# A change to a kernel

A Trainium2 kernel in raw Bass. Each change is traced through the code before it is run; then its result is given, and at the end why.

## The inputs

From the reference program:

~~~python
kernel_name = 'mk_decoder_preln_d1_seqx_r8_8033e1'
~~~

The reference program's inputs, by name, type and shape:

~~~text
x: float32 [8, 256, 128]
ctx_1024: float32 [8, 1601, 128]
fside_BxS2_0: float32 [8, 1601]
L0_attn_WQ_w: float32 [128, 128]
L0_attn_WQ_b: float32 [128]
L0_attn_WK_w: float32 [128, 128]
L0_attn_WK_b: float32 [128]
L0_attn_WV_w: float32 [128, 128]
L0_attn_WV_b: float32 [128]
L0_attn_Wo_w: float32 [128, 128]
L0_attn_Wo_b: float32 [128]
L0_xattn_wq: float32 [128, 128]
L0_xattn_bq: float32 [128]
L0_xattn_wk: float32 [128, 128]
L0_xattn_bk: float32 [128]
L0_xattn_wv: float32 [128, 128]
L0_xattn_bv: float32 [128]
L0_xattn_wo: float32 [128, 128]
L0_xattn_bo: float32 [128]
L0_ffn_gate_w: float32 [8, 128]
L0_ffn_w_gate: float32 [8, 128, 256]
L0_ffn_w_up: float32 [8, 128, 256]
L0_ffn_w_down: float32 [8, 256, 128]
~~~

## The kernel

This version passes the check below. Parts that the changes do not touch are left out, as marked.

~~~python
from contextlib import ExitStack
import numpy as np
import concourse.bass as bass
from concourse import mybir
F32 = mybir.dt.float32
BF16 = mybir.dt.bfloat16
F32R = mybir.dt.float32r
ALU = mybir.AluOpType
ACT = mybir.ActivationFunctionType
AX = mybir.AxisListType
B, T, D, H = 8, 256, 128, 16
DK = D // H
S2 = 1601
E, F = 8, 256
N = B * T
P = 128
NT = N // P
TT = T // P
# ... lines 19 to 28 left out
VW = DK + 1
RW = 512
RC = S2 // RW
RT = S2 - RC * RW
K_PART = [1, 2, 1, 2, 1, 3]
Q_PART = [1, 1, 2, 2, 3, 1]
NPROD = len(K_PART)
PROWS = NPROD * DK
MP = 3
KROWS = MP + PROWS
HALF = P // 2
# ... lines 40 to 43 left out
CT = CK // P
def sems(nc, ctx, names):
    return [ctx.enter_context(nc.semaphore(n)) for n in names.split()]
class Context:
    STORES = NPROD + 1
    LOG_STEPS = 6
    def __init__(self, nc, ctx):
        def sb(name, shape, dt=F32):
            return ctx.enter_context(nc.sbuf_tensor("c_" + name, shape, dt))
# ... lines 53 to 99 left out
    def tensor_values(self, pe, filled, drained, use, bank, i, c):
        pe.wait_ge(drained, use - 2)
        for n, t in enumerate(range(CT * c, min(CT * (c + 1), KT))):
            m = P if t < KT - 1 else LAST
            mm = pe.matmul(bank[0:m, n * D:(n + 1) * D], self.cx[i][:, t * P:t * P + m], self.wv[:],
                           start=True, stop=True)
        mm.then_inc(filled, 1)
# ... lines 107 to 168 left out
class Stacks:
    def __init__(self, nc, ctx, tag, kb, qb):
        self.kb, self.qb = kb, qb
        self.stored = sems(nc, ctx, f"{tag}_stored0 {tag}_stored1")
        self.filled = ctx.enter_context(nc.semaphore(f"{tag}_filled"))
        self.loaded = sems(nc, ctx, " ".join(f"{tag}_load_in{i}" for i in range(len(kb))))
# ... lines 175 to 184 left out
    for which, sem, value in ready:
# ... lines 186 to 191 left out
def load_self_operands(sp, scr, stacks, b, s):
    toks = slice(b * T, (b + 1) * T) if isinstance(b, int) else bass.ds(b * T, T)
    sp.dma_start(stacks.kb[s][0:2 * PROWS, :, :],
                 scr["ks_self"][:, :, :, toks].rearrange("e r n t -> (e r) n t")).then_inc(stacks.loaded[s], 16)
    for par in range(2):
        sp.dma_start(stacks.qb[s][PROWS * par:PROWS * (par + 1), par, :, :],
                     scr["qs_self"][DK * par:DK * (par + 1), :, :, toks].rearrange("d r n t -> (d r) n t"))\
          .then_inc(stacks.loaded[s], 16)
def load_cross_keys(sp, scr, stacks, b, g):
    one = slice(b, b + 1) if isinstance(b, int) else bass.ds(b, 1)
    for par in range(2):
        sp.dma_start(stacks.kb[g][HALF * par:HALF * par + PROWS, :, :],
                     scr["ks"][one, DK * par:DK * (par + 1), :, 2 * g:2 * g + 2, :]
                     .rearrange("o d r j k -> (o d r) j k")).then_inc(stacks.loaded[g], 16)
        sp.dma_start(stacks.kb[g][HALF * par + PROWS:HALF * par + KROWS, :, :],
                     scr["lw"][one].rearrange("o m j k -> (o m) j k")).then_inc(stacks.loaded[g], 16)
def load_cross_queries(sp, scr, stacks, b, g):
    toks = slice(b * T, (b + 1) * T) if isinstance(b, int) else bass.ds(b * T, T)
    for par in range(2):
        sp.dma_start(stacks.qb[g][HALF * par:HALF * par + PROWS, :, :],
                     scr["qs"][DK * par:DK * (par + 1), :, 2 * g:2 * g + 2, toks]
                     .rearrange("d r n t -> (d r) n t")).then_inc(stacks.loaded[g], 16)
# ... lines 214 to 260 left out
def norm_tensor(pe, nm, xn, ident, bank2, c):
# ... lines 262 to 264 left out
    for t in range(CT):
        mm = pe.transpose(bank2[c % 2][:, t * P:(t + 1) * P], xn[:, CT * c + t, :], ident[:])
    mm.then_inc(nm.turned, 1)
PARTS = 4
class Queries:
    def __init__(self, nc, ctx, xn, xnT):
        def sb(name, shape, dt=F32):
            return ctx.enter_context(nc.sbuf_tensor("q_" + name, shape, dt))
        self.w, self.b, self.sb, self.bo = sb("w", [D, D]), sb("b", [D, 1]), sb("sb", [D, 1]), sb("bo", [P, D])
# ... lines 274 to 312 left out
    def vector_whole(self, dve, bank, c):
        if c > 0:
            dve.wait_ge(self.split, c * 4)
        return dve.tensor_scalar(self.whole, bank[:, T:2 * T], SCALE, self.sb[:], ALU.mult, ALU.add)
    def tensor_turn(self, pe, bank, c, ident):
        pe.wait_ge(self.ready, c * TT + TT)
        for n in range(TT):
            mm = pe.transpose(bank[:, T + n * P:T + (n + 1) * P], self.xn[:, n, :], ident[:])
# ... lines 321 to 333 left out
    def pool_split(self, pool, drained, use, stored, c):
        part = self.part[c % PARTS]
        if c >= PARTS:
            pool.wait_ge(stored, (c - PARTS + 1) * 16 * NPROD)
# ... lines 338 to 351 left out
def self_projection_stage(nc, io, scr, banks, x, xn, xnT, v_all, bo, U, stacks, operands, mask,
                          ident, identb, context, queries):
    with ExitStack() as ctx:
        def sb(name, shape, dt=F32):
            return ctx.enter_context(nc.sbuf_tensor("p_" + name, shape, dt))
# ... lines 357 to 372 left out
        with nc.Block() as block:
            @block.sync
            def _(sp):
# ... lines 376 to 393 left out
                sp.wait_ge(stacks.filled, stacks.fills)
                sp.wait_ge(stacks.stored[0], 16 * 2 * NPROD)
# ... lines 396 to 398 left out
            def _(pe):
                pe.wait_ge(cst_in, 16)
                norm_tensor(pe, nm, xn, ident, banks[5:7], 0)
                for c in range(NC):
# ... lines 403 to 414 left out
                    for t in range(CT):
                        mm = pe.matmul(banks[4][:, t * D:(t + 1) * D],
                                       xnT[:, c * CK + t * P:c * CK + (t + 1) * P], wv[:],
                                       start=True, stop=True)
                    mm.then_inc(proj, 1)
# ... lines 420 to 498 left out
def tensor_sums(pe, filled, evac, drained, use, bank, u, groups, ident, beside=None):
    pe.wait_ge(evac, groups)
    pe.wait_ge(drained, use - 2)
    for t in range(TT):
        mm = pe.transpose(bank[:, t * P:(t + 1) * P], u[:, t * P:(t + 1) * P], ident[:])
    if beside is not None:
        mm = beside(bank)
    mm.then_inc(filled, 1)
def tensor_turn(pe, filled, drained, use, last_sums, tiles, bank, y, ident):
    pe.wait_ge(drained, last_sums + 1)
    pe.wait_ge(drained, use - 2)
    for n, t in enumerate(tiles):
        mm = pe.transpose(bank[:, n * P:(n + 1) * P], y[:, t, :], ident[:])
    mm.then_inc(filled, 1)
def tensor_output(pe, filled, drained, use, turned, tiles, bank, yT, wo):
    pe.wait_ge(drained, turned + 1)
    pe.wait_ge(drained, use - 2)
    for n, t in enumerate(tiles):
        mm = pe.matmul(bank[:, n * D:(n + 1) * D], yT[:, t, :], wo[:], start=True, stop=True)
    mm.then_inc(filled, 1)
def vector_sums(dve, filled, normed, drained, use, group, g, bank, rec, y, beside=None):
# ... lines 520 to 534 left out
    part = x[:, TT * b + tiles[0]:TT * b + tiles[0] + n, :] if isinstance(b, int) else \
        x[:, bass.ds(b * TT + tiles[0], n), :]
    dve.wait_ge(filled, use + 1)
    dve.tensor_tensor(part, bank[:, 0:n * D].rearrange("p (t d) -> p t d", t=n), part, ALU.add)\
       .then_inc(drained, 1)
# ... lines 540 to 550 stand in the diff
        jobs.append(("sums", G - 1))
    if u in (2, 3) and not first:
        jobs.append((("turn", "output")[u - 2], range(TT)))
    if u in (3, 5, 7):
        jobs.append(("sums", (u - 3) // 2))
    if not last and 2 <= u <= 4:
        jobs += [("scores", a) for a in range(4 * (u - 2), 4 * (u - 1))]
    if u >= 5:
        jobs += [("context values", c) for c in ([0], [1, 2], [3])[u - 5]]
    if not last and u == 5:
        jobs.append(("maxima", 0))
    return jobs
# ... lines 563 to 568 stand in the diff
    if u == SU - 1 and b == B - 1:
        return "turn", B - 2
    return None
def self_attention_stage(nc, io, scr, ring, S4, U, x, v_all, bo, stacks, operands, mask, next_stacks,
                         ident, identb, context, queries):
    with ExitStack() as ctx:
        def sb(name, shape, dt=F32):
            return ctx.enter_context(nc.sbuf_tensor("s_" + name, shape, dt))
        kb, qb = stacks.kb, stacks.qb
# ... lines 578 to 591 left out
        m_in = [m0, m1]
        load_in = stacks.loaded
        values_in = sems(nc, ctx, "s_values_in0 s_values_in1")
        S = S4.rearrange("p (u c w) -> p u c w", u=2, c=2)
        MC = 2 * GJ * MP
# ... lines 597 to 603 stand in the diff
            def _(sp):
                def load_values(b, s):
                    vsrc = v_all[:, TT * b:TT * (b + 1)] if isinstance(b, int) else \
                        v_all[:, bass.ds(b * TT, TT)]
                    sp.dma_start(vv[s][:].rearrange("p t h v -> p (t h v)"),
                                 vsrc.rearrange("p t h v -> p (t h v)")).then_inc(values_in[s], 16)
                def maxima_rows(use, s):
                    sp.wait_ge(drained, use + 1)
                    for par in range(2):
                        row = 2 * PROWS + MP * par
                        sp.dma_start(qb[s][row:row + MP, par, :, :].rearrange("p j q -> p (j q)"),
                                     mrows[MC * par:MC * (par + 1), :]).then_inc(m_in[s], 16)
                load_values(0, 0)
                store_parts(sp, operands, N // 2, 1, stacks.stored, [(2, None, 0), (1, None, 0)])
                sp.dma_start(wo[:], io["swo"]).then_inc(wo_in, 16)
                load_self_operands(sp, scr, stacks, 1, 1)
                load_values(1, 1)
                maxima_rows(SA, 0)
                sp.wait_ge(stacks.stored[1], 16 * 2 * NPROD)
                def batch(b, s, half, first, last):
                    if not first and not last:
                        sp.wait_ge(scored, SU * b)
                        load_self_operands(sp, scr, stacks, b + 1, 1 - s)
# ... lines 627 to 637 stand in the diff
                        context.store(sp, scr, b - 1, 1 - s, drained, base(b, False))
                    if b >= 3:
                        queries.store(sp, scr, q_stored, b - 3)
                    if b == 4:
                        context.store_log(sp, scr)
                    if last:
                        load_cross_keys(sp, scr, next_stacks, 0, 1)
                        load_cross_queries(sp, scr, next_stacks, 0, 1)
                    n = base(b, first)
                    for u in range(SU):
                        for kind, a in self_ring(u, first, last):
                            if kind == "maxima":
                                maxima_rows(n, 1 - s)
                            n = n + 1
                over_pairs(batch)
                queries.store(sp, scr, q_stored, B - 3)
            @block.tensor
            def _(pe):
                def scores_rows(use, r, s, a, wait):
                    par, qt, gj, cnt = self_banks()[a]
                    if wait:
                        pe.wait_ge(drained, use - 2)
                    keys = (qt + 1) * P
                    rows = slice(0, 2 * PROWS)
                    for n in range(cnt):
                        pe.matmul(ring[r][:, n * keys:(n + 1) * keys],
                                  qb[s][rows, par, gj + n, qt * P:(qt + 1) * P],
                                  kb[s][rows, gj + n, 0:keys],
                                  start=(n == 0), stop=False, skip_group_check=True)
                    out = ring[r][:].rearrange("p (n k) -> p n k", n=cnt)[:, :, qt * P:keys]
                    pe.matmul(out, identb[:], mask[:, 0, 0:cnt, :], start=False, stop=True,
                              skip_group_check=True).then_inc(filled, 1)
                def turn_maxima(use, r, nsplit):
                    pe.wait_ge(msplit, nsplit)
                    pe.wait_ge(drained, use - 2)
                    pe.transpose(ring[r][:].bitcast(BF16)[0:2 * MC, 0:P],
                                 mparts[:].rearrange("p c m n -> p (c m n)"), identb[:])\
                      .then_inc(filled, 1)
                def values(n, u, s, gn):
# ... lines 677 to 680 left out
                    for par in range(2):
                        for j in range(2):
                            t, w = 2 * j + par, T - kt * P
                            mm = pe.matmul(U[32 * t:32 * t + VW, kt * P:T],
                                           vv[s][:, kt, 4 * g + t, :],
                                           probs[:, u % 4, j, par * w:(par + 1) * w],
                                           start=(kt == 0), stop=(kt == 1), skip_group_check=True)
                    mm.then_inc(valued, 1)
                pe.wait_ge(load_in[0], 16 * NL)
                for a in range(SA):
                    scores_rows(a, a % 3, 0, a, a >= 3)
                turn_maxima(SA, SA % 3, 4)
                pe.wait_ge(context.w_in, 16 * 4)
                for c in range(CH):
                    context.tensor_keys(pe, filled, drained, SA + 1 + c, ring[(SA + 1 + c) % 3], 0, 0, c)
                def batch(b, s, half, first, last):
                    n0, rb = b * SU, (SA + 1 + CH if first else SA + 1 + SRING - 3)
                    use, k = base(b, first), 0
                    for u in range(SU):
# ... lines 700 to 706 left out
                        rows = slice(0, 2 * (PROWS + MP))
                        for j in range(2):
                            pe.matmul(S[:, u % 2, j, 0:2 * w],
                                      kb[s][rows, 2 * g + j, kt * P:(kt + 1) * P],
                                      qb[s][rows, :, 2 * g + j, kt * P:T],
                                      start=True, stop=False, skip_group_check=True)
                            mm = pe.matmul(
                                S[:, u % 2, j, 0:2 * w].rearrange("p (c q) -> p c q", c=2)[:, :, 0:P],
                                identb[:], mask[:, 1, 0:2, :], start=False, stop=True,
                                skip_group_check=True)
                        mm.then_inc(scored, 1)
                        if u == 0 and not first:
                            values(n0 - 1, SU - 1, 1 - s, None)
                        for kind, a in self_ring(u, first, last):
                            r = (rb + k) % 3
                            if kind == "scores":
                                if a == 0:
                                    pe.wait_ge(load_in[1 - s], (half + (1 + s)) * 16 * NL)
# ... lines 725 to 730 stand in the diff
                                context.tensor_values(pe, filled, drained, use + k, ring[r], s, a)
                            elif kind == "sums":
                                beside = None
                                if u == 1:
                                    last_sums = use + k
                                side = query_step(b, u)
                                if side is not None and side[0] == "turn":
                                    q_turned = use + k
                                    def beside(bank):
                                        return queries.tensor_turn(pe, bank, side[1], ident)
                                elif side is not None:
                                    def beside(bank):
                                        return queries.tensor_project(pe, drained, q_turned, bank)
                                tensor_sums(pe, filled, evac, drained, use + k, ring[r], ub[a % 2],
                                            b * G + a + 1 - (G if u == 1 else 0), ident, beside)
                            elif kind == "turn":
# ... lines 747 to 758 left out
                values(B * SU - 1, SU - 1, 1, None)
                tensor_sums(pe, filled, evac, drained, AFTER, ring[AFTER % 3], ub[(G - 1) % 2], B * G, ident,
                            lambda bank: queries.tensor_project(pe, drained, AFTER - 2, bank))
                n = AFTER + 1
                tensor_turn(pe, filled, drained, n, AFTER, range(TT), ring[n % 3], y, ident)
                tensor_output(pe, filled, drained, n + 1, n, range(TT), ring[(n + 1) % 3], yT, wo)
            @block.scalar
            def _(act):
                def evacuate(group, gn, wait):
# ... lines 768 to 770 left out
                    act.copy(ub[group % 2][:], U[:, 0:T]).then_inc(evac, 1)
                def batch(b, s, half, first, last):
                    for u in range(SU):
                        n = b * SU + u
# ... lines 775 to 783 left out
                        if u == 2:
                            context.scalar_first(act, s, half, base(b, first) + (0 if first else 5), drained)
# ... lines 786 to 792 left out
            def _(pool):
# ... lines 794 to 809 left out
                for half in range(2):
                    pool.wait_ge(stacks.stored[half], 16 * 2 * NPROD)
                next_stacks.fill(pool, range(G - 1), 1.0)
                queries.pool_clear(pool)
                def batch(b, s, half, first, last):
                    context.pool_rest(pool, s, b, first)
                    n = base(b, first)
                    for u in range(SU):
                        for kind, a in self_ring(u, first, last):
                            if kind == "sums" and u == 3:
                                projected = n
                            n = n + 1
                            if kind == "scores" and a == SA - 1:
                                split(b + 1, n)
                    if first:
                        next_stacks.fill(pool, [G - 1], 1.0)
                    else:
                        queries.pool_root(pool, b - 1)
                    if b >= 2:
                        queries.pool_split(pool, drained, projected, q_stored, b - 2)
                    context.pool_third(pool, s, b)
                    if not first:
                        queries.pool_bias(pool, x, b - 1)
# ... lines 833 to 839 left out
                queries.pool_split(pool, drained, AFTER, q_stored, B - 2)
            @block.vector
            def _(dve):
                def row_max(use, r, a):
                    par, qt, gj, cnt = self_banks()[a]
                    dve.wait_ge(filled, use + 1)
                    out = nmax[:, par, :].rearrange("p (n q) -> p n q", q=TT)[:, gj:gj + cnt, qt]
                    dve.tensor_reduce(out, ring[r][:].rearrange("p (n k) -> p n k", n=cnt), AX.X,
                                      ALU.max, negate=True).then_inc(drained, 1)
                def maxima_out(use, r, s, half, wait):
                    dve.wait_ge(filled, use + 1)
                    if wait:
                        dve.wait_ge(m_in[s], (half + 1) * 32)
                    dve.tensor_copy(mrows[:], ring[r][:].bitcast(BF16)[0:2 * MC, 0:P])\
                       .then_inc(drained, 1)
                for a in range(SA):
                    row_max(a, a % 3, a)
                maxima_out(SA, SA % 3, 0, 0, False)
                for half in range(2):
                    dve.wait_ge(stacks.stored[half], 16 * 2 * NPROD)
                dve.wait_ge(context.w_in, 16 * 4)
                for c in range(CH):
                    context.vector_keys(dve, filled, drained, SA + 1 + c, ring[(SA + 1 + c) % 3], c, 0, True)
                def batch(b, s, half, first, last):
                    use, rb, k = base(b, first), (SA + 1 + CH if first else SA + 1 + SRING - 3), 0
                    for u in range(SU):
                        for kind, a in self_ring(u, first, last):
                            r = (rb + k) % 3
                            if kind == "scores":
# ... lines 869 to 874 stand in the diff
                                context.vector_values(dve, filled, drained, use + k, ring[r], s, half, a)
                            elif kind == "sums":
                                beside = None
                                side = query_step(b, u)
                                if side is not None and side[0] == "turn":
                                    def beside(bank):
                                        return queries.vector_turned(dve, bank)
                                elif side is not None:
                                    def beside(bank):
                                        return queries.vector_whole(dve, bank, side[1])
# ... lines 885 to 887 left out
                            elif kind == "turn":
# ... lines 889 to 893 left out
                        if u == 5 and not first:
                            dve.wait_ge(drained, done)
                            queries.vector_stats(dve, x, b - 1)
                        if u == 6 and not first:
                            queries.vector_norm(dve, x, b - 1)
                dve.wait_ge(biased, 1)
                queries.vector_scale(dve)
                over_pairs(batch)
                vector_sums(dve, filled, normed, drained, AFTER, B * G - 1, G - 1, ring[AFTER % 3],
                            rec[(G - 1) % 2], y, lambda bank: queries.vector_whole(dve, bank, B - 2))
                n = AFTER + 1
                vector_turn(dve, filled, drained, n, range(TT), ring[n % 3], yT)
                vector_output(dve, filled, drained, n + 1, range(TT), ring[(n + 1) % 3], x, B - 1)
XA = 2 * 2 * TT * RC + 2
NG = B * G
EARLY = 8
TURNS = [(3, 0), (3, 5), (3, 8)]
def cross_banks():
    return [(j, qt, c, par) for j in range(2) for qt in range(TT) for c in range(RC) for par in range(2)] + \
           [(None, None, RC, par) for par in range(2)]
def first_scores(tile):
    one, total = EARLY + 3 * KT, (G + 1) * XA
    return EARLY + 3 * tile if tile <= KT else one + (total - one) * (tile - KT) // ((G - 1) * KT)
def cross_ring(g, kt, first, last):
    jobs = []
    if first:
        jobs += [("scores", (n % XA, 1 + n // XA - g))
                 for n in range(first_scores(g * KT + kt), first_scores(g * KT + kt + 1))]
    elif not (last and g >= G - 2):
        jobs += [("scores", (a, 2)) for a in range(XA * kt // KT, XA * (kt + 1) // KT)]
    busy = not (last and g >= G - 2)
    if kt == (10 - 2 * g if first else 9 if busy else 5) and not (last and g == G - 1):
        jobs.append(("maxima", 0))
    if kt == 3 and not (first and g == 0):
        jobs.append(("sums", 0))
    if last and (g, kt) in TURNS:
        jobs.append(("normed", TURNS.index((g, kt))))
    if kt in (5, 7) and g == 0 and not first:
        jobs.append((("turn", "output")[(kt - 5) // 2], range(TT)))
    return jobs
def cross_early():
    return range(EARLY)
def cross_uses(first, last):
    return sum(len(cross_ring(g, kt, first, last)) for g in range(G) for kt in range(KT))
# ... lines 938 to 940 left out
def cross_attention_stage(nc, io, scr, ring, S4, U, x, xn, xnT, stacks, ident, identb, context, queries,
                          next_norm, experts):
    with ExitStack() as ctx:
        def sb(name, shape, dt=F32):
            return ctx.enter_context(nc.sbuf_tensor("x_" + name, shape, dt))
        kb, qb = stacks.kb, stacks.qb
# ... lines 947 to 953 stand in the diff
        ub = [sb(f"u{i}", [P, T]) for i in range(2)]
        rec = [sb(f"rec{i}", [P, TT, 4]) for i in range(2)]
        y = sb("y", [P, TT, D])
        yT = sb("yT", [D, TT, P])
        (w_in, set_up, filled, drained, maxed, scored, exped, valued, evac, normed, msplit) = sems(
            nc, ctx, "x_w_in x_set_up x_ring_filled x_ring_drained x_maxed x_scored x_exped x_valued "
                     "x_evac x_normed x_msplit")
        q_turned, q_copied, q_projected, q_whole = sems(
            nc, ctx, "x_q_turned x_q_copied x_q_projected x_q_whole")
        m_in = sems(nc, ctx, "x_max_in0 x_max_in1 x_max_in2 x_max_in3")
        values_in = sems(nc, ctx, "x_values_in0 x_values_in1 x_values_in2 x_values_in3")
        load_in = stacks.loaded
        S = S4.rearrange("p (u c w) -> p u c w", u=2, c=2)
        MC = 2 * TT * MP
# ... lines 968 to 974 stand in the diff
            return PRO if first else (b - 1) * UM + PRO + U0
        def start_bank(first):
            return PRO if first else PRO + U0
        AFTER = PRO + U0 + (B - 2) * UM + UL
        with nc.Block() as block:
            @block.sync
            def _(sp):
                def load_values(b, g):
                    one = slice(b, b + 1) if isinstance(b, int) else bass.ds(b, 1)
# ... lines 984 to 986 left out
                def maxima_rows(use, g):
                    sp.wait_ge(drained, use + 1)
                    for par in range(2):
                        row = HALF * par + KROWS
                        sp.dma_start(qb[g][row:row + MP, :, :].rearrange("p j q -> p (j q)"),
                                     mrows[MC * par:MC * (par + 1), :]).then_inc(m_in[g], 16)
                load_values(0, 0)
                for g in range(2, G):
                    load_values(0, g - 1)
                    load_cross_keys(sp, scr, stacks, 0, g)
                    load_cross_queries(sp, scr, stacks, 0, g)
                load_values(0, G - 1)
# ... lines 999 to 1005 stand in the diff
                    sp.wait_ge(context.stored[i], 16 * context.STORES * (B // 2 + 1))
                sp.wait_ge(stacks.stored[0], 16 * NPROD * B)
                def batch(b, first, last):
                    n = base(b, first)
                    for g in range(G):
                        if not (first and g == 0) and not (last and g > 0):
                            sp.wait_ge(valued, b * UNITS + g * KT)
                            load_cross_keys(sp, scr, stacks, b if g == 0 else b + 1, (g - 1) % G)
                            load_cross_queries(sp, scr, stacks, b if g == 0 else b + 1, (g - 1) % G)
                            load_values(b if g == 0 else b + 1, (g - 1) % G)
                        for kt in range(KT):
                            for kind, a in cross_ring(g, kt, first, last):
                                if kind == "maxima":
                                    maxima_rows(n, (g + 1) % G)
                                n = n + 1
                over_batches(batch)
# ... lines 1022 to 1042 stand in the diff
                    pe.transpose(ring[r][:].bitcast(BF16)[0:2 * MC, 0:P],
                                 mparts[:].rearrange("p c m n -> p (c m n)"), identb[:])\
                      .then_inc(filled, 1)
                def values(n):
                    b, u = divmod(n, UNITS)
                    g, kt = divmod(u, KT)
# ... lines 1049 to 1054 left out
                    for par in range(2):
                        for j in range(2):
                            t = 2 * j + par
                            mm = pe.matmul(U[32 * t:32 * t + VW, 0:T], vv[g][0:m, kt, t, :],
                                           probs[0:m, (g * KT + kt) % 4, par, j * T:(j + 1) * T],
# ... lines 1060 to 1075 stand in the diff
                        pe.wait_ge(m_in[g], (b + 1) * 32)
                    if not (first and u < 2):
                        pe.wait_ge(exped, b * UNITS + u - 1)
                def columns_part(u, j, par):
                    g, kt = divmod(u, KT)
                    m = P if kt < KT - 1 else LAST
                    rows = slice(HALF * par, HALF * par + KROWS + MP)
                    return pe.matmul(S[0:m, u % 2, par, j * T:(j + 1) * T],
                                     kb[g][rows, j, kt * P:kt * P + m], qb[g][rows, j, :],
                                     start=True, stop=True)
                def scores_columns(b, u, first):
                    columns_wait(b, u, first)
                    for j in range(2):
                        for par in range(2):
                            mm = columns_part(u, j, par)
                    mm.then_inc(scored, 1)
# ... lines 1092 to 1099 left out
                def batch(b, first, last):
                    use, k = base(b, first), 0
                    for g in range(G):
                        for kt in range(KT):
                            u = g * KT + kt
                            jobs = cross_ring(g, kt, first, last)
                            rows = [a for kind, a in jobs if kind == "scores"]
                            def row_score(n):
                                a, ahead = rows[n]
# ... lines 1109 to 1111 left out
                                scores_rows(use + k + n, (start_bank(first) + k + n) % 3, (g + ahead) % G, a, True)
                            crossed = len(rows) == 2 and [cross_banks()[a][3] for a, ahead in rows] == [0, 1]
                            if crossed:
                                crossed_scores(b, u, first, row_score)
                            else:
                                scores_columns(b, u, first)
                                for n in range(len(rows)):
                                    row_score(n)
                            k += len(rows)
                            if b * UNITS + u >= VLAG:
                                values(b * UNITS + u - VLAG)
                            for kind, a in jobs:
                                r = (start_bank(first) + k) % 3
                                if kind == "scores":
# ... lines 1126 to 1136 left out
                                elif kind == "normed":
                                    pe.wait_ge(next_norm.ready, CT * (a + 1))
                                    pe.wait_ge(drained, use + k - 2)
                                    for n in range(CT):
                                        mm = pe.transpose(ring[r][:, n * P:(n + 1) * P],
                                                          xn[:, CT * a + n, :], ident[:])
                                    mm.then_inc(filled, 1)
# ... lines 1144 to 1151 left out
                tensor_sums(pe, filled, evac, drained, AFTER, ring[AFTER % 3],
                            ub[(G - 1) % 2], NG, ident)
                n = AFTER + 1
                tensor_turn(pe, filled, drained, n, AFTER, range(TT), ring[n % 3], y, ident)
                tensor_output(pe, filled, drained, n + 1, n, range(TT), ring[(n + 1) % 3], yT, wo)
            @block.scalar
            def _(act):
                def evacuate(g, units, groups):
# ... lines 1160 to 1162 left out
                    act.copy(ub[g % 2][:], U[:, 0:T]).then_inc(evac, 1)
                def batch(b, first, last):
                    for u in range(UNITS):
                        g, kt = divmod(u, KT)
# ... lines 1167 to 1177 left out
            def _(pool):
# ... lines 1179 to 1191 left out
                queries.pool_root(pool, B - 1)
                queries.pool_split(pool, q_whole, 0, stacks.stored[0], B - 1)
                queries.pool_bias(pool, x, B - 1)
                pool.wait_ge(set_up, 3)
                split(0)
                split(1)
                with pool.Fori(2, NG) as group:
                    split(group)
                norm_pool_root(pool, next_norm, EARLY_TILES)
# ... lines 1201 to 1215 stand in the diff
                def maxima_out(use, r, last_slot, loads):
                    dve.wait_ge(filled, use + 1)
                    if loads is not None:
                        dve.wait_ge(m_in[last_slot], loads * 32)
# ... lines 1220 to 1239 stand in the diff
                    for g in range(G):
                        for kt in range(KT):
                            for kind, a in cross_ring(g, kt, first, last):
                                r = (start_bank(first) + k) % 3
                                if kind == "scores":
                                    row_max(use + k, r, a[0], (g + a[1]) % 2)
                                elif kind == "maxima":
                                    maxima_out(use + k, r, g, b + 1)
                                elif kind == "sums":
# ... lines 1249 to 1251 left out
                                elif kind == "turn":
                                    vector_turn(dve, filled, drained, use + k, a, ring[r], yT)
                                elif kind == "normed":
# ... lines 1255 to 1260 left out
                                if whole is not None:
                                    group_max(use + k, whole)
                                    whole = None
                                if kind == "scores" and a[0] == XA - 1:
                                    whole = (g + a[1]) % 2
                                k += 1
                            if last and (g, kt) == (2, 6):
                                dve.wait_ge(next_norm.rooted, 1)
                                dve.wait_ge(stacks.stored[0], 16 * NPROD * B)
                                norm_tiles(dve, next_norm, x, xn, EARLY_TILES)
                        if g == 1 and not first:
                            dve.wait_ge(drained, done)
                            norm_stats(dve, next_norm, x, b - 1)
                            if last:
                                norm_aggregate(dve, next_norm, EARLY_TILES)
                over_batches(batch)
                vector_sums(dve, filled, normed, drained, AFTER, NG - 1, G - 1, ring[AFTER % 3],
                            rec[(G - 1) % 2], y)
                n = AFTER + 1
# ... lines 1280 to 1285 left out
class Experts:
    def __init__(self, nc, ctx):
        def sb(name, shape):
            return ctx.enter_context(nc.sbuf_tensor("e_" + name, shape, F32))
# ... lines 1290 to 1296 left out
    def self_stacks(self):
        keys = self.wd[:].rearrange("p e f d -> p (e f d)").bitcast(BF16)
        queries = [w[:].rearrange("p e f -> p (e f)").bitcast(BF16) for w in (self.wg, self.wu)]
        return ([keys[:, i * GJ * T:(i + 1) * GJ * T].rearrange("p (n t) -> p n t", n=GJ) for i in range(2)],
                [q[:, 0:2 * GJ * T].rearrange("p (c n t) -> p c n t", c=2, n=GJ) for q in queries])
def expert_stage(nc, io, banks, x, xn, xnT, ident, out, nm, experts):
    with ExitStack() as ctx:
        def sb(name, shape, dt=F32):
            return ctx.enter_context(nc.sbuf_tensor("e_" + name, shape, dt))
# ... lines 1306 to 1326 left out
        with nc.Block() as block:
# ... lines 1328 to 1338 left out
            def _(pe):
                def logits_of(c):
                    for t in range(CT * c, CT * (c + 1)):
                        mm = pe.matmul(banks[7][:, t * E:(t + 1) * E], xnT[:, t * P:(t + 1) * P], wr[:],
# ... lines 1343 to 1348 left out
                for n in range(CT):
                    mm = pe.transpose(banks[6][:, n * P:(n + 1) * P], xn[:, NT - CT + n, :], ident[:])
                mm.then_inc(nm.turned, 1)
# ... lines 1352 to 1354 left out
                def product(out, stationary, moving):
                    for n, (i, j) in enumerate(PAIRS):
                        mm = pe.matmul(out, stationary(i), moving(j), start=(n == 0),
# ... lines 1358 to 1369 left out
                def down(c, e, first):
# ... lines 1371 to 1373 left out
                    for t in range(CT):
                        for f in range(FT):
                            mm = pe.matmul(yb[e % 2][:, t * D:(t + 1) * D],
                                           hid[(FT * e + f) % 4][:, t * P:(t + 1) * P], wd[:, e, f, :],
                                           start=(f == 0), stop=(f == FT - 1), skip_group_check=True)
                    mm.then_inc(downed, 1)
# ... lines 1380 to 1444 left out
            def _(dve):
# ... lines 1446 to 1507 left out
                def piece(c, first):
                    for e in range(E):
# ... lines 1510 to 1514 left out
                        elif not first:
# ... lines 1516 to 1521 left out
def decoder_layer(nc, io, out):
    with ExitStack() as ctx:
        def sb(name, shape, dt=F32):
            return ctx.enter_context(nc.sbuf_tensor(name, shape, dt))
        def scratch(name, shape, dt):
            return nc.dram_tensor(name, shape, dt, kind="Internal").ap()
        scr = {
            "ks": scratch("scr_ks", [B, 2 * DK, NPROD, GJ, S2], BF16),
            "lw": scratch("scr_lw", [B, MP, 2, S2], BF16),
            "qs": scratch("scr_qs", [2 * DK, NPROD, GJ, N], BF16),
            "v": scratch("scr_v", [B, P, G * KT * 4 * VW], F32),
            "ks_self": scratch("scr_ks_self", [2 * DK, NPROD, GJ, N], BF16),
            "qs_self": scratch("scr_qs_self", [2 * DK, NPROD, GJ, N], BF16),
# ... lines 1535 to 1542 left out
        S4 = ctx.enter_context(nc.psum_tensor("S4", [P, 4 * 512], F32))
        ring = [ctx.enter_context(nc.psum_tensor(f"ring{i}", [P, 512], F32)) for i in range(3)]
        U = ctx.enter_context(nc.psum_tensor("U", [P, 512], F32))
        banks = [S4[:, 512 * i:512 * (i + 1)] for i in range(4)] + [r[:] for r in ring] + [U[:]]
        with ExitStack() as held:
            context, queries = Context(nc, held), Queries(nc, held, xn, xnT)
            cross_stacks = Stacks(
# ... lines 1550 to 1555 stand in the diff
                             (scr["ks_self"], [lent[2], lent[3], lent[5]], K_PART)]
            self_projection_stage(nc, io, scr, banks, x, xn, xnT, v_all, bo, U[:], self_stacks,
                                  self_operands, mask, ident, identb, context, queries)
            self_attention_stage(nc, io, scr, ring, S4[:], U, x, v_all, bo, self_stacks, self_operands,
                                 mask, cross_stacks, ident, identb, context, queries)
            cross_attention_stage(nc, io, scr, ring, S4[:], U, x, xn, xnT, cross_stacks, ident, identb, context,
                                  queries, expert_norm, experts)
        expert_stage(nc, io, banks, x, xn, xnT, ident, out, expert_norm, experts)
def _layouts(a):
# ... lines 1565 to 1578 left out
    return {
        "x": a["x"].reshape(N, D),
        "ctxT": c(a["ctx_1024"].transpose(2, 0, 1).reshape(D, B * S2)),
# ... lines 1582 to 1600 left out
def kernel(**inputs):
# ... lines 1602 to 1605 left out
    for name, a in _layouts({k: np.asarray(v) for k, v in inputs.items()}).items():
        a = np.ascontiguousarray(a)
        arrays[f"in_{name}"] = a
        io[name] = nc.dram_tensor(f"in_{name}", a.shape, mybir.dt.from_np(a.dtype),
                                  kind="ExternalInput").ap()
# ... lines 1611 to 1614 left out
~~~

## The check

Each version is built for the chip and then run in the instruction-level simulator with its race detector on. The run must end, and the outputs must be finite and agree with the reference within bounds. A version can fail by a data race, a semaphore race, a deadlock, NaN or inf, wrong values, a read of memory that it has not written, or a refusal by the build. The simulator fills memory that was never written with NaN and refuses most reads of bytes that still belong to an earlier tile.

## Change 1, to the kernel above

~~~diff
--- before.py
+++ after.py
@@ -540,11 +540,16 @@
 SU = 2 * G
 SA = 12
 SRING = SA + 1 + G + 2 + 2 * CH
+AHEAD_ROWS = 16
+def ahead_rows(u):
+    return range(AHEAD_ROWS * u // SU, AHEAD_ROWS * (u + 1) // SU)
 def self_banks():
     return [(par, 1, 2 * i, 2) for i in range(G) for par in range(2)] + \
            [(par, 0, 4 * i, 4) for i in range(2) for par in range(2)]
 def self_ring(u, first, last):
     jobs = []
+    if last:
+        jobs += [("cross rows", a) for a in ahead_rows(u)]
     if u in (0, 1) and not first:
         jobs += [("context keys", c) for c in (2 * u, 2 * u + 1)]
     if u == 1 and not first:
@@ -563,6 +568,24 @@
 def over_pairs(batch):
     for b in range(B):
         batch(b, b % 2, b // 2, b == 0, b == B - 1)
+def cross_row_scores(pe, bank, stacks, g, a):
+    j, qt, c, par = cross_banks()[a]
+    rows = slice(HALF * par, HALF * par + KROWS)
+    if c < RC:
+        return pe.matmul(bank[:], stacks.qb[g][rows, j, qt * P:(qt + 1) * P],
+                         stacks.kb[g][rows, j, RW * c:RW * (c + 1)], start=True, stop=True)
+    for n in range(2 * TT):
+        j, qt = divmod(n, TT)
+        mm = pe.matmul(bank[:, RT * n:RT * (n + 1)], stacks.qb[g][rows, j, qt * P:(qt + 1) * P],
+                       stacks.kb[g][rows, j, RW * RC:S2], start=(n == 0), stop=(n == 2 * TT - 1),
+                       skip_group_check=True)
+    return mm
+def cross_row_max(dve, bank, pmax, a):
+    j, qt, c, par = cross_banks()[a]
+    if c < RC:
+        return dve.tensor_reduce(pmax[:, par, TT * j + qt, c:c + 1], bank[:], AX.X, ALU.max)
+    return dve.tensor_reduce(pmax[:, par, :, c], bank[:, 0:2 * TT * RT].rearrange("p (n k) -> p n k", k=RT),
+                             AX.X, ALU.max)
 def query_step(b, u):
     if u in (1, 3) and b >= 2:
         return ("turn", "project")[u // 2], b - 2
@@ -597,7 +620,7 @@
         NL = 3
         def base(b, first):
             return SA + 1 + CH if first else (b - 1) * SRING + SA + 1 + SRING - 3
-        AFTER = base(B - 1, False) + SRING - SA - 1
+        AFTER = base(B - 1, False) + SRING - SA - 1 + AHEAD_ROWS
         q_stored = next_stacks.stored[0]
         with nc.Block() as block:
             @block.sync
@@ -627,11 +650,11 @@
                         sp.wait_ge(valued, SU * b)
                         load_values(b + 1, 1 - s)
                         context.load(sp, io, b + 1, 1 - s)
-                    if last:
+                    if b == B - 2:
                         sp.wait_ge(next_stacks.filled, next_stacks.fills)
                         sp.wait_ge(context.stored[0], 2 * 16 * context.STORES)
                         sp.wait_ge(context.stored_log, 16 * MP)
-                        sp.wait_ge(q_stored, 16 * NPROD * (B - 4))
+                        sp.wait_ge(q_stored, 16 * NPROD * (B - 5))
                         load_cross_keys(sp, scr, next_stacks, 0, 0)
                         load_cross_queries(sp, scr, next_stacks, 0, 0)
                     if not first:
@@ -725,6 +748,11 @@
                                 scores_rows(use + k, r, 1 - s, a, True)
                             elif kind == "maxima":
                                 turn_maxima(use + k, r, (b + 2) * 4)
+                            elif kind == "cross rows":
+                                if a == 0:
+                                    pe.wait_ge(next_stacks.loaded[0], 16 * 6)
+                                pe.wait_ge(drained, use + k - 2)
+                                cross_row_scores(pe, ring[r], next_stacks, 0, a).then_inc(filled, 1)
                             elif kind == "context keys":
                                 context.tensor_keys(pe, filled, drained, use + k, ring[r], s, half, a)
                             elif kind == "context values":
@@ -869,6 +897,9 @@
                                 row_max(use + k, r, a)
                             elif kind == "maxima":
                                 maxima_out(use + k, r, s, half, True)
+                            elif kind == "cross rows":
+                                dve.wait_ge(filled, use + k + 1)
+                                cross_row_max(dve, ring[r], next_stacks.pmax[0], a).then_inc(drained, 1)
                             elif kind == "context keys":
                                 context.vector_keys(dve, filled, drained, use + k, ring[r], a, b, first)
                             elif kind == "context values":
@@ -947,7 +978,7 @@
         vv = [sb(f"v{i}", [P, KT, 4, VW]) for i in range(G)]
         wo = sb("wo", [D, D])
         probs = sb("probs", [P, 4, 2, 2 * T])
-        pmax = [sb(f"pmax{i}", [P, 2, 2 * TT, RC + 1]) for i in range(2)]
+        pmax = stacks.pmax
         nmax, nrest, zero = (sb(n, [P, 2, 2 * TT]) for n in ("nmax", "nrest", "zero"))
         mparts = sb("mparts", [P, 2, MP, 2 * TT], BF16)
         mrows = sb("mrows", [4 * MP * TT, P], BF16)
@@ -968,7 +999,8 @@
         NL = 6
         UNITS = G * KT
         VLAG = 2
-        PRO = XA + 1 + EARLY
+        XF = XA - AHEAD_ROWS
+        PRO = XF + 1 + EARLY
         U0, UM, UL = cross_uses(True, False), cross_uses(False, False), cross_uses(False, True)
         assert UM % 3 == 0
         def base(b, first):
@@ -999,7 +1031,7 @@
                 sp.dma_start(wo[:], io["xwo"]).then_inc(w_in, 16)
                 for c in (B - 2, B - 1):
                     queries.store(sp, scr, stacks.stored[0], c)
-                maxima_rows(XA, 0)
+                maxima_rows(XF, 0)
                 context.store(sp, scr, B - 1, 1, None, None)
                 experts.load(sp, io)
                 for i in range(2):
@@ -1022,21 +1054,9 @@
             @block.tensor
             def _(pe):
                 def scores_rows(use, r, g, a, wait):
-                    j, qt, c, par = cross_banks()[a]
                     if wait:
                         pe.wait_ge(drained, use - 2)
-                    rows = slice(HALF * par, HALF * par + KROWS)
-                    if c < RC:
-                        pe.matmul(ring[r][:], qb[g][rows, j, qt * P:(qt + 1) * P],
-                                  kb[g][rows, j, RW * c:RW * (c + 1)], start=True, stop=True)\
-                          .then_inc(filled, 1)
-                        return
-                    for n in range(2 * TT):
-                        j, qt = divmod(n, TT)
-                        mm = pe.matmul(ring[r][:, RT * n:RT * (n + 1)], qb[g][rows, j, qt * P:(qt + 1) * P],
-                                       kb[g][rows, j, RW * RC:S2], start=(n == 0), stop=(n == 2 * TT - 1),
-                                       skip_group_check=True)
-                    mm.then_inc(filled, 1)
+                    cross_row_scores(pe, ring[r], stacks, g, a).then_inc(filled, 1)
                 def turn_maxima(use, r, groups):
                     pe.wait_ge(msplit, groups * 4)
                     pe.wait_ge(drained, use - 2)
@@ -1060,16 +1080,16 @@
                                            start=(kt == 0), stop=(kt == KT - 1), skip_group_check=True)
                     mm.then_inc(valued, 1)
                 pe.wait_ge(load_in[0], 16 * NL)
-                for a in range(XA):
-                    scores_rows(a, a % 3, 0, a, a >= 3)
-                    if a == 10:
+                for n in range(XF):
+                    scores_rows(n, n % 3, 0, AHEAD_ROWS + n, n >= 3)
+                    if n == 4:
                         queries.tensor_turn(pe, U, B - 1, ident).then_inc(q_turned, 1)
-                    if a == 14:
+                    if n == 7:
                         queries.tensor_project(pe, q_copied, 0, U).then_inc(q_projected, 1)
-                turn_maxima(XA, XA % 3, 1)
+                turn_maxima(XF, XF % 3, 1)
                 pe.wait_ge(load_in[1], 16 * NL)
                 for a in cross_early():
-                    scores_rows(XA + 1 + a, (XA + 1 + a) % 3, 1, a, True)
+                    scores_rows(XF + 1 + a, (XF + 1 + a) % 3, 1, a, True)
                 def columns_wait(b, u, first):
                     g, kt = divmod(u, KT)
                     if kt == 0:
@@ -1201,15 +1221,8 @@
             @block.vector
             def _(dve):
                 def row_max(use, r, a, i):
-                    j, qt, c, par = cross_banks()[a]
                     dve.wait_ge(filled, use + 1)
-                    if c < RC:
-                        dve.tensor_reduce(pmax[i][:, par, TT * j + qt, c:c + 1], ring[r][:], AX.X,
-                                          ALU.max).then_inc(drained, 1)
-                    else:
-                        dve.tensor_reduce(pmax[i][:, par, :, c],
-                                          ring[r][:, 0:2 * TT * RT].rearrange("p (n k) -> p n k", k=RT), AX.X,
-                                          ALU.max).then_inc(drained, 1)
+                    cross_row_max(dve, ring[r], pmax[i], a).then_inc(drained, 1)
                 def group_max(uses, i):
                     dve.wait_ge(drained, uses)
                     dve.tensor_reduce(nmax[:], pmax[i][:], AX.X, ALU.max, negate=True).then_inc(maxed, 1)
@@ -1220,20 +1233,19 @@
                     dve.tensor_copy(mrows[:], ring[r][:].bitcast(BF16)[0:2 * MC, 0:P])\
                        .then_inc(drained, 1)
                 queries.vector_stats(dve, x, B - 1)
-                for a in range(XA):
-                    row_max(a, a % 3, a, 0)
-                    if a == 7:
+                for n in range(XF):
+                    row_max(n, n % 3, AHEAD_ROWS + n, 0)
+                    if n == 2:
                         queries.vector_norm(dve, x, B - 1)
-                    if a == 11:
+                    if n == 5:
                         dve.wait_ge(q_turned, 1)
                         queries.vector_turned(dve, U).then_inc(q_copied, 1)
-                    if a == 15:
-                        dve.wait_ge(q_projected, 1)
-                        queries.vector_whole(dve, U, B - 1).then_inc(q_whole, 1)
-                group_max(XA, 0)
-                maxima_out(XA, XA % 3, 0, None)
+                group_max(XF, 0)
+                dve.wait_ge(q_projected, 1)
+                queries.vector_whole(dve, U, B - 1).then_inc(q_whole, 1)
+                maxima_out(XF, XF % 3, 0, None)
                 for a in cross_early():
-                    row_max(XA + 1 + a, (XA + 1 + a) % 3, a, 1)
+                    row_max(XF + 1 + a, (XF + 1 + a) % 3, a, 1)
                 def batch(b, first, last):
                     use, k = base(b, first), 0
                     whole = None if first else 1
@@ -1550,6 +1562,8 @@
                 nc, held, "x",
                 [held.enter_context(nc.sbuf_tensor(f"x_k{i}", [P, 2, S2], BF16)) for i in range(G)],
                 [held.enter_context(nc.sbuf_tensor(f"x_q{i}", [P, 2, T], BF16)) for i in range(G)])
+            cross_stacks.pmax = [held.enter_context(nc.sbuf_tensor(f"x_pmax{i}", [P, 2, 2 * TT, RC + 1], F32))
+                                 for i in range(2)]
             lent = [k[:].rearrange("p j k -> p (j k)")[:, 0:N] for k in cross_stacks.kb] + \
                    [k[:].bitcast(BF16)[:, 0:N] for k in (context.keys, context.rest)]
             self_operands = [(scr["qs_self"], [lent[0], lent[1], lent[4]], Q_PART),
~~~

### Trace

1. The hunks in order.
 - 540: `ahead_rows(u)`, 16 rows over SU units. In the last batch `self_ring` puts "cross rows" jobs ahead of all others.
 - 563: `cross_row_scores` (qb, kb, one ring bank) and `cross_row_max` (writes pmax).
 - 597: self-stage `AFTER` grows by 16.
 - 627: the cross loads of group 0 move from batch 7 to batch B-2 = 6; the q_stored wait goes to B-5.
 - 725, 869: PE and DVE branches for the new kind (loaded[0], drained, filled, pmax[0]).
 - 947: pmax comes from the stacks.
 - 968: `XF`, `PRO`.
 - 999, 1022, 1060, 1201, 1220: the cross prologue is shortened to XF rows, with query steps at n = 2, 4, 5, 7.
 - 1550: pmax is allocated under `held`.

2. Constants. `self_banks` gives 2G + 4 = 12 = SA, so G = 4 and SU = 8. The context chunks 0..3 give CH = 4. SRING = 12+1+4+2+8 = 27. XA = 2*2*2*3+2 = 26, XF = 10, PRO = 19. `ahead_rows(u)` is {2u, 2u+1}; u = 7 gives 14, 15. `cross_banks()[0..15]` all have c < 3, so the tail branch is not taken in the self stage.

3. Do the ring numbers stay aligned? base(7) = 6*27+37 = 199. The last batch has 16 cross rows, 4 keys, 4 sums, turn, output and 4 values: 30 uses. AFTER = 199+27-12-1+16 = 229 = 199+30. 199 % 3 = 1, and rb = 37 also gives 1, so AFTER%3 continues the bank sequence. At u = 7 the jobs are two rows, sums, values; the sums are use 227 = AFTER-2, as the final `tensor_project(pe, drained, AFTER - 2, bank)` expects. Closed.

4. Are operands present before the early rows? Loads issued at b = 6: two rounds of (keys, lw) plus two queries make 6 DMAs on loaded[0], and PE waits `16 * 6`. The sources: query stores at b = 3, 4, 5 give three, matching B-5 = 3; `store_log` is issued at b = 4; context batches 0, 2 and 4 have been stored by b = 5, above the waited two. Rows 0..50 and 64..114 are read. Query rows 48..50 and 112..114 come from `next_stacks.fill`, covered by `sp.wait_ge(next_stacks.filled, next_stacks.fills)`. None waits for something later in the SP stream. The matmul contracts bf16 rows starting at 0 or 64 into 512 fp32, one bank, which the Trainium skill's PSUM page allows.

5. Is the bank handoff sound? PE waits `drained, use + k - 2`; for offset 0 that is 197, so use 196, the previous occupant of the bank, is drained. DVE waits `filled, use + k + 1` and increments drained by one. Both engines take the same job list, as do SP's `n` and the pool's `n` for `projected`. Closed for these counters.

6. Does any consumer hold a literal offset into the batch instead of walking `self_ring`? The scalar block has one: `context.scalar_first(act, s, half, base(b, first) + (0 if first else 5), drained)`, called at u == 2. In an ordinary batch such as b = 3, offsets 0, 1 are keys 0, 1; offsets 2, 3 are keys 2, 3; offset 4 is the sums. drained at base+5 therefore includes all four `vector_keys` results. In the first batch base is SA+1+CH = 17, again just past the four prologue keys. The number thus marks a point after every key chunk has been evacuated.

7. Batch 7 after the change, by offset:
 - u = 0: rows 0, 1 at 0, 1; keys 0, 1 at 2, 3.
 - u = 1: rows 2, 3 at 4, 5; keys 2, 3 at 6, 7; sums at 8.
 drained counts 199+8 = 207 once keys 3 is out of PSUM, but the scalar argument is still 199+5 = 204. At 204 only rows 0, 1, keys 0, 1 and row 2 have drained. Key chunks 2 and 3 may still be unwritten by DVE. The `scalar_first` body is left out; its printed arguments are the drained semaphore and this threshold.

8. Could another printed chain order ACT behind keys 3? The exponent of u = 2 would follow `scored` of u = 2. PE issues that after the sums at offset 8, whose wait is drained >= use-2 = 205 for use 207, so offsets 0..5 are drained. Keys at offsets 6, 7 are known only to be filled by PE, not drained by DVE. For `tensor_sums`, `evac` comes from ACT's own U copy and says nothing of keys 2 or 3. The architecture page of the Trainium skill says engines run independently and synchronise only through semaphores. So this threshold alone does not keep ACT's first split of the batch 7 keys from reading the columns of chunks 2 and 3 while DVE is writing them. The suspicion stays open and becomes the finding.

9. Could the wait inside be larger than its argument? For the first batch the argument is already complete, and the normal value 5 is one past the needed 4. An internal addition of three or more would be needed to cover 207, and nothing printed suggests it. The splits after it (`scalar_second`, `pool_rest`, `pool_third`) go by their own counts.

10. The cross prologue. Rows 16..25 are used with n = 0..9, and `group_max(XF, 0)` waits drained 10; pmax[0] columns from the self stage were written by the same DVE in the earlier Block, under the held name. PE turns at n = 4 after DVE's norm at n = 2; DVE waits q_turned after n = 5, and PE projects at n = 7, waiting on the copy DVE makes after row 5. DVE needs only rows 0..5 for that, so no cycle. `vector_whole` precedes `maxima_out` on DVE, whose drained lets SP load m_in and PE start columns, hence values into U follow the read. Closed.

11. PRO = 10+1+8 = 19 continues prologue uses 0..18; banks follow `start_bank`, so the cross bodies are consistent. The pmax pair is 2*4*4*4 = 128 bytes each per partition, a negligible addition to the self stage.

12. Weighing. The loads, ring numbers and prologue hold. The remaining suspicion is the fixed `+ 5`, which no longer reaches past the context keys in batch 7: by that count alone, ACT's read of the context keys is unordered with DVE's writes of chunks 2 and 3. A race detector should report this before any value comparison; stale values would be the lesser form. The forecast is a data race, with the reservation that `scalar_first` itself is not printed.

Verdict before the run: it fails with a data race (chance of passing: 12 in 100).

### Result

The version failed with a semaphore race.

~~~text
SemaphoreRace: Pool (I-11794) waits for semaphore $139 x_stored0 >= 384, which can be met by SP (I-632) (incremented it to 304), SP (I-633) (incremented it to 320), SP (I-634) (incremented it to 336), SP (I-635) (incremented it to 352), SP (I-636) (incremented it to 368), SP (I-637) (incremented it to 384) and also by SP (I-669) (incremented it to 496), SP (I-670) (incremented it to 512), SP (I-671) (incremented it to 528), SP (I-672) (incremented it to 544), SP (I-673) (incremented it to 560), SP (I-674) (incremented it to 576): on hardware the wait may pass after either.
~~~

## Trying a fix

Pool's wait for `x_stored0 >= 384` is `pool_split(..., stacks.stored[0], B - 1)`: (7-4+1)*16*6 = 384, query stores 0 to 3. The 304 to 384 belong to store 3, issued at b = 6; the 496 to 576 belong to store 5, issued after `over_pairs`. Both precede Pool's wait, so store 5 must follow store 3's increments. The old `last` wait for B-4 stores ordered that; change 1 moved it to b = 6 and lowered it to B-5, 288, before store 3 is issued. SP must again wait for 384 in the last batch, before store 4. The early loads still need only 288 at b = 6. The count in `scalar_first` likewise ignores moved work: step 7's offset becomes 9, past four rows, four keys and the sums.

~~~diff
--- before.py
+++ after.py
@@ -659,4 +659,6 @@
                         load_cross_queries(sp, scr, next_stacks, 0, 0)
                     if not first:
+                        if last:
+                            sp.wait_ge(q_stored, 16 * NPROD * (B - 4))
                         context.store(sp, scr, b - 1, 1 - s, drained, base(b, False))
                     if b >= 3:
@@ -811,5 +813,6 @@
                             evacuate(group % G, b * G + group, not (first and u < 6))
                         if u == 2:
-                            context.scalar_first(act, s, half, base(b, first) + (0 if first else 5), drained)
+                            context.scalar_first(act, s, half,
+                                                 base(b, first) + (0 if first else 9 if last else 5), drained)
                         if u == 4:
                             context.scalar_second(act, s, b)
~~~

Stores 4 and 5 are issued only after SP has seen 384, so neither can stand in for store 3. Stores 0 to 3 are already issued there, so the wait adds no cycle. ACT's offset 9 ends at the same sums as offset 5 in an ordinary batch, so its dependencies keep their order. The remaining risk is a further fixed count in the left-out `Context` or DVE lines that the cross rows shift. Chance of passing: 82 in 100.

The patched version passed the check.

The run confirms the 384 wait, which cures the semaphore race; the patched version was not run on a chip. The rule needs the wait only before `queries.store(sp, scr, q_stored, b - 3)`; that placement was not run. The `scalar_first` hunk rests on a guess at a left-out body: the printed lines show that offset 5 no longer reaches past the context keys in the last batch, but not what the body needs the count for. No message named it and no run tested it alone.

## Why change 1 failed

The rule is in the Trainium skill's DMA page: DMAs in flight on one semaphore can fill each other's count. Until the change, SP's wait for B-4 stores in the last batch protected Pool's threshold, because only finished stores could then meet it. Why the message omits the store of c = 4 is not shown.

A chip could be harmed: 7 % 4 = 3 % 4, so Pool may overwrite `part[3]` while c = 3's store still reads it. That was not run.

The trace in hindsight. Step 4 went wrong. It judged the changed wait only as protection for the moved loads: "query stores at b = 3, 4, 5 give three, matching B-5 = 3". That count is right for the loads. Step 4 never asked what else the removed 384 wait ordered, such as the `pool_split` wait with c = B - 1 in the cross stage.

Steps 6 to 9 built a data race on `(0 if first else 5)`. The offsets are right (keys 2 and 3 at 6 and 7, threshold 204), but what `scalar_first` reads or waits for is unprinted, so step 12 ranked an inference as the first failure. The message named a semaphore race instead. The patched version raises that offset in the same try as the wait, so its pass neither proves nor refutes the suspicion. Step 12's "The loads, ring numbers and prologue hold" left the semaphore's other waiter out.

To carry over. When a change moves or lowers a wait on a semaphore shared by successive DMAs, list every other wait on it. For each that is not already met by increments its waiter knows have landed, check that every increment it does not count is ordered after the wait itself or after the increments it counts.
